# A change to a kernel

A Trainium2 kernel in raw Bass. Each change is traced through the code before it is run; then its result is given, and at the end why.

## The inputs

From the reference program:

~~~python
kernel_name = 'mk_dlrm_tower_d1_rec_r8_3f83d3'
~~~

The reference program's inputs, by name, type and shape:

~~~text
dense_ctx: float32 [1024, 16]
ids: int32 [1024, 32]
tbl_0: float32 [12500, 64]
tbl_1: float32 [125000, 64]
tbl_2: float32 [125000, 64]
tbl_3: float32 [1250, 64]
tbl_4: float32 [1250, 64]
tbl_5: float32 [125000, 64]
tbl_6: float32 [1000, 64]
tbl_7: float32 [1250, 64]
tbl_8: float32 [12500, 64]
tbl_9: float32 [12500, 64]
tbl_10: float32 [12500, 64]
tbl_11: float32 [1000, 64]
tbl_12: float32 [1250, 64]
tbl_13: float32 [1250, 64]
tbl_14: float32 [1250, 64]
tbl_15: float32 [12500, 64]
tbl_16: float32 [1000, 64]
tbl_17: float32 [1000, 64]
tbl_18: float32 [1250, 64]
tbl_19: float32 [1000, 64]
tbl_20: float32 [1000, 64]
tbl_21: float32 [1000, 64]
tbl_22: float32 [1000, 64]
tbl_23: float32 [1250, 64]
tbl_24: float32 [12500, 64]
tbl_25: float32 [1250, 64]
tbl_26: float32 [1250, 64]
tbl_27: float32 [12500, 64]
tbl_28: float32 [1250, 64]
tbl_29: float32 [1250, 64]
tbl_30: float32 [1000, 64]
tbl_31: float32 [1000, 64]
W_top1: float32 [208, 512]
b_top1: float32 [512]
W_top2: float32 [512, 256]
b_top2: float32 [256]
W_top3: float32 [256, 1]
L0_rec_W1: float32 [128, 1024]
L0_rec_b1: float32 [128]
L0_rec_W2: float32 [128, 2048]
L0_rec_b2: float32 [128]
~~~

## The kernel

This version passes the check below.

~~~python
from contextlib import ExitStack
import concourse.bass as bass
from concourse import mybir
F32 = mybir.dt.float32
F32R = mybir.dt.float32r
BF16 = mybir.dt.bfloat16
I32 = mybir.dt.int32
U32 = mybir.dt.uint32
ALU = mybir.AluOpType
ACT = mybir.ActivationFunctionType
AX_X = mybir.AxisListType.X
P = 128
FIELDS = 32
D = 64
NB = 1024
TILES = NB // P
DD = 4
N = DD * P
PER_TILE = D // DD
CHUNKS = TILES * PER_TILE
HID = 64
CIN = 128
DENSE = 16
TOP1, TOP2 = 512, 256
PARTS = 3
YS, XS = 4, 4
BETA = (31, 30, 16, 13)
B16 = 2
SPLIT = XS - 1
E_WHOLE = 3
WHOLE_RING = 10
RAW_RING = 10
PART_RING = 10
WHOLE = (YS - 1) + YS + E_WHOLE
L1_AT = YS - 1
PARTS_AFTER = 7
Y_FROM = (2, 3, 4)
L1_AFTER = (3, 3, 4, 4)
PAIRS = (YS - 1) * SPLIT + 1
GATHER_IN = PER_TILE - 3
EMB_TILES = 2
MT1, MT2 = TOP1 // P, TOP2 // P
HALF = 512
def whole_before(c):
    return c * WHOLE + YS
def dlrm_tower(nc, dense, ids, tables, W_top1, b_top1, W_top2, b_top2, W_top3,
               W1a, W1b, b1, W2, b2, identity, select, out):
    with ExitStack() as ctx:
        def sb(name, shape, dt=F32):
            return ctx.enter_context(nc.sbuf_tensor(name, shape, dt))
        def sem(name):
            return ctx.enter_context(nc.semaphore(name))
        idx = sb("idx", [P, TILES, FIELDS], I32)
        idxs = sb("idxs", [P, FIELDS], I32)
        land = sb("land", [P, FIELDS, D])
        emb = sb("emb", [P, FIELDS, EMB_TILES * D])
        ident = sb("ident", [P, P])
        sel = sb("sel", [PARTS * FIELDS, YS + 1, P], BF16)
        identb = sb("identb", [P, P], BF16)
        w1t = sb("w1t", [P, YS + 1, CIN])
        w2t = sb("w2t", [P, YS * XS, CIN])
        w16h = sb("w16h", [P, CIN], F32R)
        w16l = sb("w16l", [P, CIN], F32R)
        bias1 = sb("bias1", [P, 1])
        bias2 = sb("bias2", [P, 1])
        parts = sb("parts", [P, DD, PARTS, FIELDS], BF16)
        rest = sb("rest", [P, DD, FIELDS])
        stack = sb("stack", [PARTS * FIELDS, 2, N], BF16)
        bsb = sb("bsb", [P, 2, N])
        w2h = sb("w2h", [P, PAIRS, CIN], F32R)
        w2l = sb("w2l", [P, PAIRS, CIN], F32R)
        whole = sb("whole", [P, WHOLE_RING, N])
        raw = sb("raw", [P, RAW_RING, N])
        high = sb("high", [P, PART_RING, N], F32R)
        low = sb("low", [P, PART_RING, N], F32R)
        xr = sb("xr", [P, 2, XS, N])
        raw16 = sb("raw16", [FIELDS, N])
        p16 = sb("p16", [P, N], F32R)
        d1 = sb("d1", [P, N])
        d2 = sb("d2", [P, N])
        z1 = sb("z1", [P, TILES * N])
        z2 = sb("z2", [P, TILES * N])
        za = sb("za", [P, NB])
        zb = xr[:, 0, 0:NB // N, :].rearrange("p r n -> p (r n)")
        zo = raw[:, 0:NB // N, :].rearrange("p r n -> p (r n)")
        wt1 = sb("wt1", [P, 2, TOP1])
        wt2 = sb("wt2", [P, MT1, TOP2])
        wt3 = sb("wt3", [P, MT2])
        bt1 = sb("bt1", [P, MT1])
        bt2 = sb("bt2", [P, MT2])
        ysb = land[0:1, :, :].rearrange("p f d -> p (f d)")[:, 0:NB]
        h1, h2 = whole[:, 0:MT1, :], whole[:, MT1:MT1 + MT2, :]
        w1s = whole[:, WHOLE_RING - 3, :].rearrange("p (j o) -> p j o", o=CIN)
        sel32 = whole[0:PARTS * FIELDS, WHOLE_RING - 2:, :].rearrange("p r n -> p (r n)")[:, 0:(YS + 1) * P]\
            .rearrange("p (j n) -> p j n", n=P)
        ybank = ctx.enter_context(nc.psum_tensor("ybank", [P, YS + 1, N], F32))
        misc = ctx.enter_context(nc.psum_tensor("misc", [P, N], F32))
        acc2 = ctx.enter_context(nc.psum_tensor("acc2", [P, 2, N], F32))
        misc_b = misc[:, :].bitcast(BF16)
        def ytile(j, parity):
            return ybank[:, YS if j == 0 and parity else j, :]
        s_idx = sem("s_idx")
        s_const = sem("s_const")
        s_w = sem("s_w")
        s_top = sem("s_top")
        s_gath = sem("s_gath")
        s_rows = sem("s_rows")
        s_idxs = sem("s_idxs")
        s_zero = sem("s_zero")
        s_cast = sem("s_cast")
        s_w1 = sem("s_w1")
        s_w2 = sem("s_w2")
        s_hi = sem("s_hi")
        s_rest = sem("s_rest")
        s_mid = sem("s_mid")
        s_parts = sem("s_parts")
        s_tp = sem("s_tp")
        s_stack = sem("s_stack")
        s_bgen = sem("s_bgen")
        s_b = sem("s_b")
        s_y = sem("s_y")
        s_whole = sem("s_whole")
        s_raw16 = sem("s_raw16")
        s_high16 = sem("s_high16")
        s_p16 = sem("s_p16")
        s_raw = sem("s_raw")
        s_high = sem("s_high")
        s_low = sem("s_low")
        s_wused = sem("s_wused")
        s_sum1 = sem("s_sum1")
        s_pused = sem("s_pused")
        s_x = sem("s_x")
        s_shuf = sem("s_shuf")
        s_d1 = sem("s_d1")
        s_d2 = sem("s_d2")
        s_z1 = sem("s_z1")
        s_z2 = sem("s_z2")
        s_sumd = sem("s_sumd")
        s_zf = sem("s_zf")
        s_mm = sem("s_mm")
        s_act = sem("s_act")
        s_out = sem("s_out")
        block = ctx.enter_context(nc.Block())
        @block.sync
        def _(sp):
            sp.dma_start(idx[:, :, :], ids.rearrange("(t p) f -> p t f", p=P)).then_inc(s_idx, 16)
            sp.dma_start(ident[:, :], identity).then_inc(s_const, 16)
            sp.dma_start(sel32[:, :, :], select.rearrange("p (j n) -> p j n", n=P)).then_inc(s_const, 16)
            sp.dma_start(w1t[:, :, :], W1a.rearrange("p (t o) -> p t o", o=CIN)).then_inc(s_w, 16)
            sp.dma_start(w1s[:, :, :], W1b.rearrange("p (t o) -> p t o", o=CIN)).then_inc(s_w, 16)
            sp.dma_start(w2t[:, :, :], W2.rearrange("p (t o) -> p t o", o=CIN)).then_inc(s_w, 16)
            sp.dma_start(bias1[:, :], b1).then_inc(s_w, 16)
            sp.dma_start(bias2[:, :], b2).then_inc(s_w, 16)
            sp.wait_ge(s_zero, 3)
            z_rows = HID + CIN
            sp.dma_start(wt1[HID:P, 0, :], W_top1[0:HID, :]).then_inc(s_top, 16)
            sp.dma_start(wt1[:, 1, :], W_top1[HID:z_rows, :]).then_inc(s_top, 16)
            sp.dma_start(wt1[0:DENSE, 0, :], W_top1[z_rows:z_rows + DENSE, :]).then_inc(s_top, 16)
            sp.dma_start(wt2[:, :, :], W_top2.rearrange("(k p) n -> p k n", p=P)).then_inc(s_top, 16)
            sp.dma_start(wt3[:, :], W_top3).then_inc(s_top, 16)
            sp.dma_start(bt1[:, :], b_top1).then_inc(s_top, 16)
            sp.dma_start(bt2[:, :], b_top2).then_inc(s_top, 16)
            sp.dma_start(za[0:DENSE, :], dense).then_inc(s_top, 16)
            for t in range(EMB_TILES):
                sp.wait_ge(s_gath, 16 * FIELDS * (t + 1))
                sp.dma_start(emb[:, :, t * D:(t + 1) * D], land[:, :, :]).then_inc(s_rows, 16)
            with sp.Fori(EMB_TILES, TILES) as t:
                sp.wait_ge(s_gath, t * (16 * FIELDS) + 16 * FIELDS)
                sp.wait_ge(s_parts, t * PER_TILE - PER_TILE)
                sp.dma_start(emb[:, :, bass.ds(t % EMB_TILES * D, D)], land[:, :, :]).then_inc(s_rows, 16)
            sp.wait_ge(s_act, 2 * (MT1 + MT2 + 1))
            sp.dma_start(out.rearrange("b o -> o b"), ysb[0:1, :]).then_inc(s_out, 16)
            sp.wait_ge(s_out, 16)
        @block.gpsimd
        def _(pool):
            def gather(f):
                nc.gpsimd.indirect_dma_start(
                    land[:, f, :], None, tables[f],
                    bass.IndirectOffsetOnAxis(idxs[:, f:f + 1].bitcast(U32), 0)).then_inc(s_gath, 16)
            def next_rows(t):
                nc.gpsimd.tensor_copy(idxs[:, :], idx[:, t, :] if isinstance(t, int) else
                                      idx[:, bass.ds(t, 1), :].rearrange("p t f -> p (t f)")).then_inc(s_idxs, 1)
            def low_parts(c, tiles):
                for i in tiles:
                    pool.wait_ge(s_high, c * PAIRS + i + 1)
                    if not (isinstance(c, int) and c == 0 and i < PART_RING):
                        pool.wait_ge(s_pused, c * PAIRS + (i + 1 - PART_RING))
                    nc.gpsimd.tensor_tensor(low[:, i % PART_RING, :], raw[:, i % RAW_RING, :],
                                            high[:, i % PART_RING, :].bitcast(F32), ALU.subtract)\
                      .then_inc(s_low, 1)
            def iteration(c, fields):
                low_parts(c, range(PAIRS))
                for f in fields:
                    gather(f)
            pool.wait_ge(s_idx, 16)
            next_rows(0)
            pool.wait_ge(s_idxs, 1)
            for f in range(FIELDS):
                gather(f)
            def share(g):
                return range(min(g, GATHER_IN) * FIELDS // GATHER_IN, min(g + 1, GATHER_IN) * FIELDS // GATHER_IN)
            pool.wait_ge(s_rows, 16)
            next_rows(1)
            pool.wait_ge(s_idxs, 2)
            for g in range(PER_TILE):
                iteration(g, share(g))
            with pool.Fori(1, TILES - 1) as t:
                pool.wait_ge(s_rows, t * 16 + 16)
                next_rows(t + 1)
                pool.wait_ge(s_idxs, t + 2)
                for g in range(PER_TILE):
                    iteration(t * PER_TILE + g, share(g))
            with pool.Fori(CHUNKS - PER_TILE, CHUNKS) as c:
                iteration(c, ())
        def transpose_parts(pe, c):
            pe.wait_ge(s_parts, c + 1)
            for dd in range(DD):
                last = nc.tensor.transpose(misc_b[0:PARTS * FIELDS, dd * P:(dd + 1) * P],
                                           parts[:, dd, :, :].rearrange("p k f -> p (k f)"), identb[:, :])
            last.then_inc(s_tp, 1)
        def make_y(j, parity):
            nc.tensor.matmul(ytile(j, parity), sel[:, j, :], stack[:, parity, :],
                             start=True, stop=True).then_inc(s_y, 1)
        def make_b(pe, c, parity):
            pe.wait_ge(s_stack, c + 1)
            nc.tensor.matmul(misc[:, :], sel[:, YS, :], stack[:, parity, :],
                             start=True, stop=True).then_inc(s_bgen, 1)
        def use_whole(pe, before, k, psum, weights, start, stop=False):
            pe.wait_ge(s_whole, before + k + 1)
            nc.tensor.matmul(psum, weights, whole[:, (k - L1_AT) % WHOLE_RING, :], start=start, stop=stop)\
              .then_inc(s_wused, 1)
        def use_p16(pe, c):
            pe.wait_ge(s_p16, c + 1)
            nc.tensor.matmul(misc[:, :], w16h[:, :], p16[:, :], start=False, stop=False)
            nc.tensor.matmul(misc[:, :], w16l[:, :], p16[:, :], start=False, stop=True).then_inc(s_sum1, 1)
        def use_split(pe, c, k, psum, last=False):
            slot = k % PART_RING
            pe.wait_ge(s_high, c * PAIRS + k + 1)
            nc.tensor.matmul(psum, w2h[:, k, :], high[:, slot, :], start=False, stop=False)
            nc.tensor.matmul(psum, w2l[:, k, :], high[:, slot, :], start=False, stop=False)
            pe.wait_ge(s_low, c * PAIRS + k + 1)
            nc.tensor.matmul(psum, w2h[:, k, :], low[:, slot, :], start=False, stop=last)\
              .then_inc(s_pused, 1)
        @block.tensor
        def _(pe):
            pe.wait_ge(s_const, 32)
            pe.wait_ge(s_w, 16 * 5)
            pe.wait_ge(s_w1, 2)
            pe.wait_ge(s_w2, 6)
            pe.wait_ge(s_cast, 2)
            transpose_parts(pe, 0)
            make_b(pe, 0, 0)
            for j in range(YS):
                make_y(j, 0)
            pe.wait_ge(s_b, 1)
            for j in range(YS):
                use_whole(pe, -L1_AT, L1_AT + j, misc[:, :], w1t[:, j, :], start=(j == 0))
            use_p16(pe, 0)
            def use_last(c, parity):
                use_split(pe, c, PAIRS - 1, acc2[:, parity, :], last=True)
            def next_parts(c):
                pe.wait_ge(s_x, 2 * c)
                pe.wait_ge(s_d1, c)
                transpose_parts(pe, c)
            next_parts(1)
            def iteration(c, parity, last=False, last2=False, first=False):
                at = whole_before(c)
                sum2 = acc2[:, parity, :]
                if not last:
                    make_b(pe, c + 1, 1 - parity)
                    make_y(0, 1 - parity)
                if not first:
                    use_last(c - 1, 1 - parity)
                for j in range(1, YS):
                    if j == 1 and not (isinstance(c, int) and c < 2):
                        pe.wait_ge(s_d2, c - 1)
                    use_whole(pe, at, j - 1, sum2, w2t[:, j * XS, :], start=(j == 1))
                for j in range(1, YS):
                    for a in range(1, XS):
                        k = (j - 1) * SPLIT + a - 1
                        if not last:
                            if k in Y_FROM:
                                turn = Y_FROM.index(k) + 1
                                pe.wait_ge(s_raw, c * PAIRS + turn * SPLIT)
                                make_y(turn, 1 - parity)
                        use_split(pe, c, k, sum2)
                        if not last and k in L1_AFTER:
                            for i in [i for i in range(YS) if L1_AFTER[i] == k]:
                                if i == 0:
                                    pe.wait_ge(s_b, c + 2)
                                use_whole(pe, at, L1_AT + i, misc[:, :], w1t[:, i, :], start=(i == 0))
                            if k == L1_AFTER[-1]:
                                use_p16(pe, c + 1)
                        if not (last or last2) and k == PARTS_AFTER:
                            next_parts(c + 2)
                for a in range(E_WHOLE):
                    use_whole(pe, at, L1_AT + (0 if last else YS) + a, sum2, w2t[:, a, :], start=False)
            iteration(0, 0, first=True)
            iteration(1, 1)
            with pe.Fori(2, CHUNKS - 3, 2) as c:
                iteration(c, 0)
                iteration(c + 1, 1)
            iteration(CHUNKS - 2, 0, last2=True)
            iteration(CHUNKS - 1, 1, last=True)
            use_last(CHUNKS - 1, 1)
            pe.wait_ge(s_top, 16 * 8)
            n = 0
            for half in range(NB // HALF):
                cols = slice(half * HALF, (half + 1) * HALF)
                pe.wait_ge(s_zf, 2 * (half + 1))
                for m in range(MT1):
                    if n >= YS:
                        pe.wait_ge(s_act, n - YS + 1)
                    for k, z in enumerate((za, zb)):
                        last = nc.tensor.matmul(ybank[:, n % YS, :], wt1[:, k, m * P:(m + 1) * P], z[:, cols],
                                                start=(k == 0), stop=(k == 1))
                    last.then_inc(s_mm, 1)
                    n += 1
                for m in range(MT2):
                    pe.wait_ge(s_act, n)
                    for k in range(MT1):
                        last = nc.tensor.matmul(ybank[:, n % YS, :], wt2[:, k, m * P:(m + 1) * P],
                                                h1[:, k, :], start=(k == 0), stop=(k == MT1 - 1))
                    last.then_inc(s_mm, 1)
                    n += 1
                pe.wait_ge(s_act, n)
                for k in range(MT2):
                    last = nc.tensor.matmul(ybank[0:1, n % YS, :], wt3[:, k:k + 1], h2[:, k, :],
                                            start=(k == 0), stop=(k == MT2 - 1))
                last.then_inc(s_mm, 1)
                n += 1
        def chunk_rows(c):
            return emb[:, :, bass.ds(c % (EMB_TILES * PER_TILE) * DD, DD)].rearrange("p f d -> p d f")
        def split_high(act, c):
            act.wait_ge(s_rows, c // PER_TILE * 16 + 16)
            act.wait_ge(s_tp, c)
            nc.scalar.copy(parts[:, :, 0, :], chunk_rows(c)).then_inc(s_hi, 1)
        def split_middle(act, c):
            act.wait_ge(s_rest, c + 1)
            nc.scalar.copy(parts[:, :, 1, :], rest[:, :, :]).then_inc(s_mid, 1)
        def copy_stack(act, c, parity):
            act.wait_ge(s_tp, c + 1)
            nc.scalar.copy(stack[:, parity, :], misc_b[0:PARTS * FIELDS, 0:N]).then_inc(s_stack, 1)
        def copy_b(act, c, parity):
            act.wait_ge(s_bgen, c + 1)
            nc.scalar.copy(bsb[:, parity, :], misc[:, :]).then_inc(s_b, 1)
        def high_part(act, c, i):
            act.wait_ge(s_raw, c * PAIRS + i + 1)
            if not (isinstance(c, int) and c == 0 and i < PART_RING):
                act.wait_ge(s_pused, c * PAIRS + (i + 1 - PART_RING))
            nc.scalar.copy(high[:, i % PART_RING, :], raw[:, i % RAW_RING, :]).then_inc(s_high, 1)
        def high16(act, c):
            act.wait_ge(s_raw16, c + 1)
            if not (isinstance(c, int) and c == 0):
                act.wait_ge(s_sum1, c)
            nc.scalar.copy(p16[0:FIELDS, :], raw16[:, :]).then_inc(s_high16, 1)
        def relu_x(act, c, parity):
            act.wait_ge(s_sum1, c + 1)
            for half in range(2):
                nc.scalar.activation(xr[half * HID:(half + 1) * HID, parity, 0, :], misc[0:HID, :], ACT.Relu,
                                     bias=bias1[0:HID, :]).then_inc(s_x, 1)
        def relu_direct(act, c, parity):
            if parity == 0 and not (isinstance(c, int) and c == 0):
                act.wait_ge(s_z1, c // 2)
            nc.scalar.activation(d1[0:HID, :] if parity else d1[HID:P, :], misc[HID:P, :], ACT.Relu, bias=bias1[HID:P, :]).then_inc(s_d1, 1)
        def relu2(act, c, parity):
            act.wait_ge(s_pused, c * PAIRS + PAIRS)
            if not (isinstance(c, int) and c == 0):
                act.wait_ge(s_z2, c)
            nc.scalar.activation(d2[:, :], acc2[:, parity, :], ACT.Relu, bias=bias2[:, :]).then_inc(s_d2, 1)
        @block.scalar
        def _(act):
            act.wait_ge(s_const, 32)
            nc.scalar.copy(identb[:, :], ident[:, :]).then_inc(s_cast, 1)
            nc.scalar.copy(sel[:, :, :], sel32[:, :, :]).then_inc(s_cast, 1)
            act.wait_ge(s_w, 16 * 5)
            act.wait_ge(s_rows, 16)
            nc.scalar.copy(parts[:, :, 0, :], emb[:, :, 0:DD].rearrange("p f d -> p d f")).then_inc(s_hi, 1)
            split_middle(act, 0)
            copy_stack(act, 0, 0)
            copy_b(act, 0, 0)
            high16(act, 0)
            split_high(act, 1)
            split_middle(act, 1)
            relu_x(act, 0, 0)
            relu_direct(act, 0, 0)
            copy_stack(act, 1, 1)
            def iteration(c, parity, last1=False, last2=False, first=False):
                for i in range(PAIRS):
                    high_part(act, c, i)
                    if i == 1 and not last2:
                        split_high(act, c + 2)
                    if i == 2 and not first:
                        relu2(act, c - 1, 1 - parity)
                    if i == 0 and not last1:
                        copy_b(act, c + 1, 1 - parity)
                    if i == 8 and not last1:
                        high16(act, c + 1)
                    if i == 8 and not last2:
                        split_middle(act, c + 2)
                if not last1:
                    relu_x(act, c + 1, 1 - parity)
                    relu_direct(act, c + 1, 1 - parity)
                if not last2:
                    copy_stack(act, c + 2, parity)
            iteration(0, 0, first=True)
            iteration(1, 1)
            with act.Fori(2, CHUNKS - 3, 2) as c:
                iteration(c, 0)
                iteration(c + 1, 1)
            iteration(CHUNKS - 2, 0, last2=True)
            iteration(CHUNKS - 1, 1, last1=True, last2=True)
            relu2(act, CHUNKS - 1, 1)
            act.wait_ge(s_top, 16 * 8)
            n = 0
            for half in range(NB // HALF):
                cols = slice(half * HALF, (half + 1) * HALF)
                for m in range(MT1):
                    act.wait_ge(s_mm, n + 1)
                    nc.scalar.activation(h1[:, m, :], ybank[:, n % YS, :], ACT.Relu,
                                         bias=bt1[:, m:m + 1]).then_inc(s_act, 1)
                    n += 1
                for m in range(MT2):
                    act.wait_ge(s_mm, n + 1)
                    nc.scalar.activation(h2[:, m, :], ybank[:, n % YS, :], ACT.Relu,
                                         bias=bt2[:, m:m + 1]).then_inc(s_act, 1)
                    n += 1
                act.wait_ge(s_mm, n + 1)
                nc.scalar.copy(ysb[0:1, cols], ybank[0:1, n % YS, :]).then_inc(s_act, 1)
                n += 1
        def split_rest(dve, c):
            dve.wait_ge(s_hi, c + 1)
            nc.vector.tensor_tensor(rest[:, :, :], chunk_rows(c), parts[:, :, 0, :], ALU.subtract)\
              .then_inc(s_rest, 1)
        def split_low(dve, c):
            dve.wait_ge(s_mid, c + 1)
            nc.vector.tensor_tensor(parts[:, :, 2, :], rest[:, :, :], parts[:, :, 1, :], ALU.subtract)\
              .then_inc(s_parts, 1)
        def make_whole(dve, before, k, y, x, wait=True):
            if wait:
                dve.wait_ge(s_wused, before + k + 1 - WHOLE_RING)
            nc.vector.tensor_tensor(whole[:, (k - L1_AT) % WHOLE_RING, :], y, x, ALU.mult).then_inc(s_whole, 1)
        def products1(dve, c, parity, before, k, first=False):
            dve.wait_ge(s_b, c + 1)
            for j in range(YS):
                dve.wait_ge(s_y, YS * c + j + 1)
                if j == 0:
                    rows = slice(B16 * FIELDS, (B16 + 1) * FIELDS)
                    nc.vector.tensor_tensor(raw16[:, :], ytile(0, parity)[0:FIELDS, :], bsb[rows, parity, :],
                                            ALU.mult).then_inc(s_raw16, 1)
                if j == 2:
                    dve.wait_ge(s_high16, c + 1)
                    nc.vector.tensor_tensor(p16[FIELDS:2 * FIELDS, :], raw16[:, :], p16[0:FIELDS, :].bitcast(F32),
                                            ALU.subtract).then_inc(s_p16, 1)
                make_whole(dve, before, k + j, ytile(j, parity), bsb[:, parity, :],
                           wait=not isinstance(c, int) or c > 1)
        def make_split(dve, c, k, y, x):
            if not (isinstance(c, int) and c == 0 and k < RAW_RING):
                dve.wait_ge(s_low, c * PAIRS + (k + 1 - RAW_RING))
            nc.vector.tensor_tensor(raw[:, k % RAW_RING, :], y, x, ALU.mult).then_inc(s_raw, 1)
        def add_z(dve, c, z, d, ready, done, before):
            dve.wait_ge(ready, c + 1)
            if not isinstance(c, int) or before > 0:
                dve.wait_ge(done, before)
            here = z[:, bass.ds(c // PER_TILE * N, N)]
            nc.vector.tensor_tensor(here, here, d[:, :], ALU.add).then_inc(done, 1)
        @block.vector
        def _(dve):
            nc.vector.memset(p16[:, :].bitcast(F32), 0.0).then_inc(s_zero, 1)
            nc.vector.memset(za[:, :], 0.0).then_inc(s_zero, 1)
            nc.vector.memset(wt1[:, 0, :], 0.0).then_inc(s_zero, 1)
            nc.vector.memset(z1[:, :], 0.0).then_inc(s_zero, 1)
            nc.vector.memset(z2[:, :], 0.0).then_inc(s_zero, 1)
            dve.wait_ge(s_w, 16 * 5)
            nc.vector.tensor_tensor(w1t[:, 1:YS, :], w1t[:, 1:YS, :], w1s[:, 1:YS, :], ALU.add).then_inc(s_w1, 1)
            nc.vector.tensor_tensor(w1t[:, 0, :], w1t[:, 0, :], w1s[:, 0, :], ALU.add).then_inc(s_w1, 1)
            triples = w2t[:, XS:, :].rearrange("p (j a) o -> p j (a o)", a=XS)[:, :, CIN:]
            in_order = [(w[:, 0:PAIRS - 1, :].rearrange("p (j a) o -> p j (a o)", a=SPLIT), w[:, PAIRS - 1, :])
                        for w in (w2h, w2l)]
            sources = (triples, w2t[:, XS - 1, :], w1t[:, YS, :])
            highs, lows = in_order[0] + (w16h[:, :],), in_order[1] + (w16l[:, :],)
            for high_w, w in zip(highs, sources):
                nc.vector.tensor_copy(high_w, w).then_inc(s_w2, 1)
            dve.wait_ge(s_w2, 3)
            for low_w, high_w, w in zip(lows, highs, sources):
                nc.vector.tensor_tensor(low_w, w, high_w.bitcast(F32), ALU.subtract).then_inc(s_w2, 1)
            split_rest(dve, 0)
            split_low(dve, 0)
            dve.wait_ge(s_zero, 5)
            products1(dve, 0, 0, -L1_AT, L1_AT, first=True)
            split_rest(dve, 1)
            split_low(dve, 1)
            def iteration(c, parity, last1=False, last2=False, first=False):
                at = whole_before(c)
                dve.wait_ge(s_x, 2 * c + 2)
                dve.wait_ge(s_y, YS * c + YS)
                def shuffle(a):
                    nc.vector.stream_shuffle(xr[:, parity, a, :], xr[:, parity, 0, :],
                                             [(i + a) % FIELDS for i in range(FIELDS)]).then_inc(s_shuf, 1)
                for j in range(1, YS):
                    if j == YS - 1:
                        shuffle(1)
                    make_whole(dve, at, j - 1, ytile(j, parity), xr[:, parity, 0, :], wait=not first)
                for j in range(1, YS):
                    for a in range(1, XS):
                        if j == 1:
                            if a + 1 < XS:
                                shuffle(a + 1)
                            dve.wait_ge(s_shuf, c * SPLIT + a)
                        make_split(dve, c, (j - 1) * SPLIT + a - 1, ytile(j, parity), xr[:, parity, a, :])
                    if j == 2 and not last2:
                        split_rest(dve, c + 2)
                if not last1:
                    products1(dve, c + 1, 1 - parity, at, L1_AT)
                make_split(dve, c, PAIRS - 1, ytile(0, parity), xr[:, parity, XS - 1, :])
                if parity:
                    add_z(dve, c, z1, d1, s_d1, s_z1, c // 2)
                if not first:
                    add_z(dve, c - 1, z2, d2, s_d2, s_z2, c - 1)
                if not last2:
                    split_low(dve, c + 2)
                skip = 0 if last1 else YS
                for a in range(E_WHOLE):
                    make_whole(dve, at, L1_AT + skip + a, ytile(0, parity), xr[:, parity, a, :])
            iteration(0, 0, first=True)
            iteration(1, 1)
            with dve.Fori(2, CHUNKS - 3, 2) as c:
                iteration(c, 0)
                iteration(c + 1, 1)
            iteration(CHUNKS - 2, 0, last2=True)
            iteration(CHUNKS - 1, 1, last1=True, last2=True)
            def sum_d(z, rows, out, to, half):
                wide = slice(half * HALF * DD, (half + 1) * HALF * DD)
                return nc.vector.tensor_reduce(
                    out[to, half * HALF:(half + 1) * HALF].rearrange("p (t b) -> p t b", b=P),
                    z[rows, wide].rearrange("p (t d b) -> p t b d", d=DD, b=P), AX_X, ALU.add)
            direct, other = slice(HID, P), slice(0, HID)
            dve.wait_ge(s_low, CHUNKS * PAIRS)
            for half in range(NB // HALF):
                cols = slice(half * HALF, (half + 1) * HALF)
                if half:
                    add_z(dve, CHUNKS - 1, z2, d2, s_d2, s_z2, CHUNKS - 1)
                dve.wait_ge(s_z1, CHUNKS // 2)
                sum_d(z1, direct, za, direct, half).then_inc(s_sumd, 1)
                sum_d(z1, other, zo, direct, half).then_inc(s_sumd, 1)
                dve.wait_ge(s_sumd, 2 * half + 2)
                nc.vector.tensor_tensor(za[direct, cols], za[direct, cols], zo[direct, cols], ALU.add)\
                  .then_inc(s_zf, 1)
                dve.wait_ge(s_z2, CHUNKS if half else CHUNKS - 1)
                sum_d(z2, slice(0, P), zb, slice(0, P), half).then_inc(s_zf, 1)
def kernel(**inputs):
    import numpy as np
    import concourse.bacc as bacc
    from concourse.bass_utils import run_bass_kernel_spmd
    select = np.zeros((PARTS * FIELDS, YS + 1, 4, FIELDS), np.float32)
    for j in range(YS + 1):
        for q in range(4):
            turn = BETA[q] if j == YS else 4 * j + 16 * (q // 2)
            for i in range(FIELDS):
                select[(i + turn) % FIELDS::FIELDS, j, q, i] = 1.0
    def pair_rows(q, i, j, a):
        y = (i + 4 * j + 16 * (q // 2)) % FIELDS
        return (32 * (q % 2) + (i + a) % FIELDS, y)
    q, i = (v.reshape(-1) for v in np.meshgrid(np.arange(4), np.arange(FIELDS), indexing="ij"))
    w1 = np.asarray(inputs["L0_rec_W1"]).reshape(CIN, FIELDS, FIELDS)
    w2 = np.asarray(inputs["L0_rec_W2"]).reshape(CIN, HID, FIELDS)
    w1a = np.zeros((P, YS + 1, CIN), w1.dtype)
    w1b = np.zeros((P, YS, CIN), w1.dtype)
    for j in range(YS):
        y, b = (i + 4 * j + 16 * (q // 2)) % FIELDS, (i + np.array(BETA)[q]) % FIELDS
        w1a[:, j], w1b[:, j] = w1[:, y, b].T, w1[:, b, y].T
    w1b[B16 * FIELDS:(B16 + 1) * FIELDS, 0] = 0
    first = np.arange(FIELDS)
    for half in range(2):
        w1a[half * FIELDS:(half + 1) * FIELDS, YS] = w1[:, first, (first + 16) % FIELDS].T
    w2p = np.stack([w2[(slice(None), *pair_rows(q, i, j, a))].T for j in range(YS) for a in range(XS)], axis=1)
    arrays = {f"tbl_{f}": np.ascontiguousarray(inputs[f"tbl_{f}"]) for f in range(FIELDS)}
    for name in ("ids", "W_top1", "W_top2"):
        arrays[name] = np.ascontiguousarray(inputs[name])
    arrays["dense"] = np.ascontiguousarray(np.asarray(inputs["dense_ctx"]).T)
    for name, parts in (("b_top1", MT1), ("b_top2", MT2), ("W_top3", MT2), ("L0_rec_b1", 1), ("L0_rec_b2", 1)):
        arrays[name] = np.ascontiguousarray(np.asarray(inputs[name]).reshape(parts, P).T)
    arrays["W1a"], arrays["W1b"], arrays["W2"] = w1a.reshape(P, -1), w1b.reshape(P, -1), w2p.reshape(P, -1)
    arrays["identity"] = np.eye(P, dtype=np.float32)
    arrays["select"] = select.reshape(PARTS * FIELDS, (YS + 1) * P)
    nc = bacc.Bacc("TRN2", target_bir_lowering=False, num_devices=1)
    aps = {name: nc.dram_tensor(f"in_{name}", a.shape, mybir.dt.from_np(a.dtype), kind="ExternalInput").ap()
           for name, a in arrays.items()}
    out = nc.dram_tensor("out", (NB, 1), F32, kind="ExternalOutput").ap()
    dlrm_tower(nc, aps["dense"], aps["ids"], [aps[f"tbl_{f}"] for f in range(FIELDS)],
               aps["W_top1"], aps["b_top1"], aps["W_top2"], aps["b_top2"], aps["W_top3"],
               aps["W1a"], aps["W1b"], aps["L0_rec_b1"], aps["W2"], aps["L0_rec_b2"],
               aps["identity"], aps["select"], out)
    r = run_bass_kernel_spmd(nc, [{f"in_{name}": a for name, a in arrays.items()}], core_ids=[0])
    return r.results[0]["out"]
~~~

## The check

Each version is built for the chip and then run in the instruction-level simulator with its race detector on. The run must end, and the outputs must be finite and agree with the reference within bounds. A version can fail by a data race, a semaphore race, a deadlock, NaN or inf, wrong values, a read of memory that it has not written, or a refusal by the build. The simulator fills memory that was never written with NaN and refuses most reads of bytes that still belong to an earlier tile.

## Change 1, to the kernel above

~~~diff
--- before.py
+++ after.py
@@ -26,17 +26,18 @@
 YS, XS = 4, 4
 BETA = (31, 30, 16, 13)
 B16 = 2
-SPLIT = XS - 1
+SPLITS = ((1, 0), (1, 1), (1, 2), (1, 3), (2, 1), (2, 2), (2, 3), (3, 1), (3, 2), (3, 3), (0, 3))
+PAIRS = len(SPLITS)
+LAST_OF = (None, 3, 6, 9)
 E_WHOLE = 3
-WHOLE_RING = 10
-RAW_RING = 10
-PART_RING = 10
-WHOLE = (YS - 1) + YS + E_WHOLE
-L1_AT = YS - 1
-PARTS_AFTER = 7
-Y_FROM = (2, 3, 4)
-L1_AFTER = (3, 3, 4, 4)
-PAIRS = (YS - 1) * SPLIT + 1
+WHOLE = 2 + YS + E_WHOLE
+WHOLE_RING = 9
+RAW_RING = 11
+PART_RING = 11
+L1_AT = 2
+PARTS_AFTER = 8
+Y_FROM = (None, 4, 5, 6)
+L1_AFTER = (4, 4, 5, 5)
 GATHER_IN = PER_TILE - 3
 EMB_TILES = 2
 MT1, MT2 = TOP1 // P, TOP2 // P
@@ -65,7 +66,8 @@
         bias2 = sb("bias2", [P, 1])
         parts = sb("parts", [P, DD, PARTS, FIELDS], BF16)
         rest = sb("rest", [P, DD, FIELDS])
-        stack = sb("stack", [PARTS * FIELDS, 2, N], BF16)
+        stack_raw = sb("stack_raw", [P, 2, N], BF16)
+        stack = stack_raw[0:PARTS * FIELDS, :, :]
         bsb = sb("bsb", [P, 2, N])
         w2h = sb("w2h", [P, PAIRS, CIN], F32R)
         w2l = sb("w2l", [P, PAIRS, CIN], F32R)
@@ -74,7 +76,9 @@
         high = sb("high", [P, PART_RING, N], F32R)
         low = sb("low", [P, PART_RING, N], F32R)
         xr = sb("xr", [P, 2, XS, N])
-        raw16 = sb("raw16", [FIELDS, N])
+        at_low, at_high = slice(64, 96), slice(96, P)
+        in16 = slice(64, P)
+        raw16 = stack_raw[at_high, :, :].rearrange("p s n -> p (s n)").bitcast(F32)
         p16 = sb("p16", [P, N], F32R)
         d1 = sb("d1", [P, N])
         d2 = sb("d2", [P, N])
@@ -82,7 +86,7 @@
         z2 = sb("z2", [P, TILES * N])
         za = sb("za", [P, NB])
         zb = xr[:, 0, 0:NB // N, :].rearrange("p r n -> p (r n)")
-        zo = raw[:, 0:NB // N, :].rearrange("p r n -> p (r n)")
+        zo = xr[:, 0, NB // N:, :].rearrange("p r n -> p (r n)")
         wt1 = sb("wt1", [P, 2, TOP1])
         wt2 = sb("wt2", [P, MT1, TOP2])
         wt3 = sb("wt3", [P, MT2])
@@ -151,7 +155,7 @@
             sp.dma_start(w2t[:, :, :], W2.rearrange("p (t o) -> p t o", o=CIN)).then_inc(s_w, 16)
             sp.dma_start(bias1[:, :], b1).then_inc(s_w, 16)
             sp.dma_start(bias2[:, :], b2).then_inc(s_w, 16)
-            sp.wait_ge(s_zero, 3)
+            sp.wait_ge(s_zero, 2)
             z_rows = HID + CIN
             sp.dma_start(wt1[HID:P, 0, :], W_top1[0:HID, :]).then_inc(s_top, 16)
             sp.dma_start(wt1[:, 1, :], W_top1[HID:z_rows, :]).then_inc(s_top, 16)
@@ -231,8 +235,8 @@
               .then_inc(s_wused, 1)
         def use_p16(pe, c):
             pe.wait_ge(s_p16, c + 1)
-            nc.tensor.matmul(misc[:, :], w16h[:, :], p16[:, :], start=False, stop=False)
-            nc.tensor.matmul(misc[:, :], w16l[:, :], p16[:, :], start=False, stop=True).then_inc(s_sum1, 1)
+            nc.tensor.matmul(misc[:, :], w16h[in16, :], p16[in16, :], start=False, stop=False)
+            nc.tensor.matmul(misc[:, :], w16l[in16, :], p16[in16, :], start=False, stop=True).then_inc(s_sum1, 1)
         def use_split(pe, c, k, psum, last=False):
             slot = k % PART_RING
             pe.wait_ge(s_high, c * PAIRS + k + 1)
@@ -246,7 +250,7 @@
             pe.wait_ge(s_const, 32)
             pe.wait_ge(s_w, 16 * 5)
             pe.wait_ge(s_w1, 2)
-            pe.wait_ge(s_w2, 6)
+            pe.wait_ge(s_w2, 10)
             pe.wait_ge(s_cast, 2)
             transpose_parts(pe, 0)
             make_b(pe, 0, 0)
@@ -271,28 +275,25 @@
                     make_y(0, 1 - parity)
                 if not first:
                     use_last(c - 1, 1 - parity)
-                for j in range(1, YS):
-                    if j == 1 and not (isinstance(c, int) and c < 2):
-                        pe.wait_ge(s_d2, c - 1)
-                    use_whole(pe, at, j - 1, sum2, w2t[:, j * XS, :], start=(j == 1))
-                for j in range(1, YS):
-                    for a in range(1, XS):
-                        k = (j - 1) * SPLIT + a - 1
-                        if not last:
-                            if k in Y_FROM:
-                                turn = Y_FROM.index(k) + 1
-                                pe.wait_ge(s_raw, c * PAIRS + turn * SPLIT)
-                                make_y(turn, 1 - parity)
-                        use_split(pe, c, k, sum2)
-                        if not last and k in L1_AFTER:
-                            for i in [i for i in range(YS) if L1_AFTER[i] == k]:
-                                if i == 0:
-                                    pe.wait_ge(s_b, c + 2)
-                                use_whole(pe, at, L1_AT + i, misc[:, :], w1t[:, i, :], start=(i == 0))
-                            if k == L1_AFTER[-1]:
-                                use_p16(pe, c + 1)
-                        if not (last or last2) and k == PARTS_AFTER:
-                            next_parts(c + 2)
+                if not (isinstance(c, int) and c < 2):
+                    pe.wait_ge(s_d2, c - 1)
+                for j in range(2, YS):
+                    use_whole(pe, at, j - 2, sum2, w2t[:, j * XS, :], start=(j == 2))
+                for k in range(PAIRS - 1):
+                    if not last and k in Y_FROM:
+                        j = Y_FROM.index(k)
+                        pe.wait_ge(s_raw, c * PAIRS + (LAST_OF[j] + 1))
+                        make_y(j, 1 - parity)
+                    use_split(pe, c, k, sum2)
+                    if not last and k in L1_AFTER:
+                        for i in [i for i in range(YS) if L1_AFTER[i] == k]:
+                            if i == 0:
+                                pe.wait_ge(s_b, c + 2)
+                            use_whole(pe, at, L1_AT + i, misc[:, :], w1t[:, i, :], start=(i == 0))
+                        if k == L1_AFTER[-1]:
+                            use_p16(pe, c + 1)
+                    if not (last or last2) and k == PARTS_AFTER:
+                        next_parts(c + 2)
                 for a in range(E_WHOLE):
                     use_whole(pe, at, L1_AT + (0 if last else YS) + a, sum2, w2t[:, a, :], start=False)
             iteration(0, 0, first=True)
@@ -353,7 +354,7 @@
             act.wait_ge(s_raw16, c + 1)
             if not (isinstance(c, int) and c == 0):
                 act.wait_ge(s_sum1, c)
-            nc.scalar.copy(p16[0:FIELDS, :], raw16[:, :]).then_inc(s_high16, 1)
+            nc.scalar.copy(p16[at_high, :], raw16).then_inc(s_high16, 1)
         def relu_x(act, c, parity):
             act.wait_ge(s_sum1, c + 1)
             for half in range(2):
@@ -446,11 +447,11 @@
                 dve.wait_ge(s_y, YS * c + j + 1)
                 if j == 0:
                     rows = slice(B16 * FIELDS, (B16 + 1) * FIELDS)
-                    nc.vector.tensor_tensor(raw16[:, :], ytile(0, parity)[0:FIELDS, :], bsb[rows, parity, :],
+                    nc.vector.tensor_tensor(raw16, ytile(0, parity)[0:FIELDS, :], bsb[rows, parity, :],
                                             ALU.mult).then_inc(s_raw16, 1)
                 if j == 2:
                     dve.wait_ge(s_high16, c + 1)
-                    nc.vector.tensor_tensor(p16[FIELDS:2 * FIELDS, :], raw16[:, :], p16[0:FIELDS, :].bitcast(F32),
+                    nc.vector.tensor_tensor(p16[at_low, :], raw16, p16[at_high, :].bitcast(F32),
                                             ALU.subtract).then_inc(s_p16, 1)
                 make_whole(dve, before, k + j, ytile(j, parity), bsb[:, parity, :],
                            wait=not isinstance(c, int) or c > 1)
@@ -466,7 +467,6 @@
             nc.vector.tensor_tensor(here, here, d[:, :], ALU.add).then_inc(done, 1)
         @block.vector
         def _(dve):
-            nc.vector.memset(p16[:, :].bitcast(F32), 0.0).then_inc(s_zero, 1)
             nc.vector.memset(za[:, :], 0.0).then_inc(s_zero, 1)
             nc.vector.memset(wt1[:, 0, :], 0.0).then_inc(s_zero, 1)
             nc.vector.memset(z1[:, :], 0.0).then_inc(s_zero, 1)
@@ -474,19 +474,19 @@
             dve.wait_ge(s_w, 16 * 5)
             nc.vector.tensor_tensor(w1t[:, 1:YS, :], w1t[:, 1:YS, :], w1s[:, 1:YS, :], ALU.add).then_inc(s_w1, 1)
             nc.vector.tensor_tensor(w1t[:, 0, :], w1t[:, 0, :], w1s[:, 0, :], ALU.add).then_inc(s_w1, 1)
-            triples = w2t[:, XS:, :].rearrange("p (j a) o -> p j (a o)", a=XS)[:, :, CIN:]
-            in_order = [(w[:, 0:PAIRS - 1, :].rearrange("p (j a) o -> p j (a o)", a=SPLIT), w[:, PAIRS - 1, :])
-                        for w in (w2h, w2l)]
-            sources = (triples, w2t[:, XS - 1, :], w1t[:, YS, :])
-            highs, lows = in_order[0] + (w16h[:, :],), in_order[1] + (w16l[:, :],)
-            for high_w, w in zip(highs, sources):
-                nc.vector.tensor_copy(high_w, w).then_inc(s_w2, 1)
-            dve.wait_ge(s_w2, 3)
-            for low_w, high_w, w in zip(lows, highs, sources):
-                nc.vector.tensor_tensor(low_w, w, high_w.bitcast(F32), ALU.subtract).then_inc(s_w2, 1)
+            runs = [(0, XS, XS), (LAST_OF[1] + 1, 2 * XS + 1, 3), (LAST_OF[2] + 1, 3 * XS + 1, 3), (PAIRS - 1, XS - 1, 1)]
+            for to, t, size in runs:
+                nc.vector.tensor_copy(w2h[:, to:to + size, :], w2t[:, t:t + size, :]).then_inc(s_w2, 1)
+            nc.vector.tensor_copy(w16h[in16, :], w1t[in16, YS, :]).then_inc(s_w2, 1)
+            dve.wait_ge(s_w2, len(runs) + 1)
+            for to, t, size in runs:
+                nc.vector.tensor_tensor(w2l[:, to:to + size, :], w2t[:, t:t + size, :],
+                                        w2h[:, to:to + size, :].bitcast(F32), ALU.subtract).then_inc(s_w2, 1)
+            nc.vector.tensor_tensor(w16l[in16, :], w1t[in16, YS, :], w16h[in16, :].bitcast(F32),
+                                    ALU.subtract).then_inc(s_w2, 1)
             split_rest(dve, 0)
             split_low(dve, 0)
-            dve.wait_ge(s_zero, 5)
+            dve.wait_ge(s_zero, 4)
             products1(dve, 0, 0, -L1_AT, L1_AT, first=True)
             split_rest(dve, 1)
             split_low(dve, 1)
@@ -497,18 +497,17 @@
                 def shuffle(a):
                     nc.vector.stream_shuffle(xr[:, parity, a, :], xr[:, parity, 0, :],
                                              [(i + a) % FIELDS for i in range(FIELDS)]).then_inc(s_shuf, 1)
-                for j in range(1, YS):
-                    if j == YS - 1:
-                        shuffle(1)
-                    make_whole(dve, at, j - 1, ytile(j, parity), xr[:, parity, 0, :], wait=not first)
-                for j in range(1, YS):
-                    for a in range(1, XS):
-                        if j == 1:
-                            if a + 1 < XS:
-                                shuffle(a + 1)
-                            dve.wait_ge(s_shuf, c * SPLIT + a)
-                        make_split(dve, c, (j - 1) * SPLIT + a - 1, ytile(j, parity), xr[:, parity, a, :])
-                    if j == 2 and not last2:
+                make_split(dve, c, 0, ytile(1, parity), xr[:, parity, 0, :])
+                make_whole(dve, at, 0, ytile(2, parity), xr[:, parity, 0, :], wait=not first)
+                shuffle(1)
+                make_whole(dve, at, 1, ytile(3, parity), xr[:, parity, 0, :], wait=not first)
+                for k, (j, a) in enumerate(SPLITS[1:-1], 1):
+                    if j == 1:
+                        if a + 1 < XS:
+                            shuffle(a + 1)
+                        dve.wait_ge(s_shuf, c * (XS - 1) + a)
+                    make_split(dve, c, k, ytile(j, parity), xr[:, parity, a, :])
+                    if k == LAST_OF[2] and not last2:
                         split_rest(dve, c + 2)
                 if not last1:
                     products1(dve, c + 1, 1 - parity, at, L1_AT)
@@ -535,7 +534,6 @@
                     out[to, half * HALF:(half + 1) * HALF].rearrange("p (t b) -> p t b", b=P),
                     z[rows, wide].rearrange("p (t d b) -> p t b d", d=DD, b=P), AX_X, ALU.add)
             direct, other = slice(HID, P), slice(0, HID)
-            dve.wait_ge(s_low, CHUNKS * PAIRS)
             for half in range(NB // HALF):
                 cols = slice(half * HALF, (half + 1) * HALF)
                 if half:
@@ -571,8 +569,8 @@
         w1a[:, j], w1b[:, j] = w1[:, y, b].T, w1[:, b, y].T
     w1b[B16 * FIELDS:(B16 + 1) * FIELDS, 0] = 0
     first = np.arange(FIELDS)
-    for half in range(2):
-        w1a[half * FIELDS:(half + 1) * FIELDS, YS] = w1[:, first, (first + 16) % FIELDS].T
+    for part in (2, 3):
+        w1a[part * FIELDS:(part + 1) * FIELDS, YS] = w1[:, first, (first + 16) % FIELDS].T
     w2p = np.stack([w2[(slice(None), *pair_rows(q, i, j, a))].T for j in range(YS) for a in range(XS)], axis=1)
     arrays = {f"tbl_{f}": np.ascontiguousarray(inputs[f"tbl_{f}"]) for f in range(FIELDS)}
     for name in ("ids", "W_top1", "W_top2"):
~~~

### Trace

1. The diff, in order.
- Constants: `SPLITS` has 11 pairs, so `PAIRS` = 11. `LAST_OF` = (None, 3, 6, 9). `WHOLE` = 9, `WHOLE_RING` = 9, `RAW_RING` and `PART_RING` = 11, `L1_AT` = 2. `PARTS_AFTER` = 8, `Y_FROM` = (None, 4, 5, 6), `L1_AFTER` = (4, 4, 5, 5).
- Buffers: `stack_raw` spans 128 partitions, with `stack` on 0-95 and `raw16` as an F32 view of 96-127. `zo` moves from `raw` to `xr[:, 0, 2:4]`.
- SP: `s_zero` wait 3 to 2.
- PE: `use_p16` contracts partitions 64-127. `s_w2` wait 6 to 10. The iteration has two leading wholes and one flat loop over splits.
- ACT: `high16` writes `p16[96:128]`.
- DVE: `raw16` and `p16[64:96]` operands; the `p16` memset is gone; weights are split by `runs`; `s_zero` wait 5 to 4; the iteration is reordered; the final `s_low` wait is gone.
- Host: `w1a[:, YS]` rows move to 64-127.

2. SBUF space, bytes per partition. idx 1024, idxs 128, land 8192, emb 16384, ident 512, sel 1280, identb 256, w1t 2560, w2t 8192: 38528. w16h and w16l 1024, biases 8, parts 768, rest 512, stack_raw 2048, bsb 4096: 46984. w2h and w2l 11264: 58248. whole 18432: 76680. raw, high, low 3 x 22528: 144264. xr 16384, p16, d1, d2 6144: 166792. z1, z2 32768, za 4096, wt1 4096, wt2 4096, small ones 32: 211880. The usable size in the Trainium skill's SBUF page, about 208 KiB, is 212992. About 1.1 KB remains, so it fits, closely.

3. `raw16` view: 2 x 512 BF16 is 2048 bytes, which is 512 F32. `stack` readers and `copy_stack` stay on partitions 0-95, so the halves are disjoint. In the subtraction, both SBUF inputs, `raw16` and `p16[at_high]`, start in quadrant 3, which avoids the mixed-quadrant case. The multiply has one PSUM and one SBUF input. `p16` rows 96-127 come from ACT and 64-95 from DVE; PE reads only `in16`, so the removed memset leaves no unwritten read. The matmul starts at partition 64 with 64 rows, a 32-aligned row group. Weights at 64-127 match the host's parts 2 and 3.

4. Zero semaphore: the remaining memsets are za, wt1, z1, z2, four in all. `wait_ge(s_zero, 2)` covers za and wt1, and the DVE wait of 4 covers the rest.

5. Weight runs: (0,4,4), (4,9,3), (7,13,3), (10,3,1). These give turns j=1 with a=0..3, j=2 with a=1..3, j=3 with a=1..3, and (0,3), matching `SPLITS`. Five copies, a wait for 5, five subtractions: PE's 10 is reached.

6. Does the ring of 9 wholes collide? Initial products (before = -2, k = 2..5) take slots 0-3. Chunk 0 has at = 4: k=0,1 take slots 7, 8; k=2..5 slots 0-3; k=6..8 slots 4-6. Slots 0-3 are rewritten without a wait in chunk 0, but DVE has passed `wait_ge(s_x, 2)`, which follows `s_sum1` and hence the first four matmuls. Chunk 1, k=0 waits for `s_wused` >= 13+1-9 = 5, the use of the previous slot 7. Closed. `w1s` is slot 6, `sel32` slots 7-8; both are read before chunk 0's overwrites, since `s_y` follows PE's `s_w1` and `s_cast` waits.

7. Raw and part rings equal `PAIRS`, so slots stay consistent across chunks. DVE waits for `s_low` of the same k one chunk earlier. Y bank reuse: y1 waits for `s_raw` >= 11c+4, y2 for 11c+7, y3 for 11c+10. These follow the last DVE reads of banks 1, 2, 3.

8. Can PE get each first-layer product before it needs it? In `iteration(0, 0, first=True)`, `s_y` is 4 from the prologue. `make_y(0, 1)` makes it 5. The flat loop runs k=0..3 with nothing extra.
- k=4: `j = Y_FROM.index(k)` is 1. PE waits for `s_raw` >= 4 and `make_y(1, 1)` makes `s_y` 6. After the split, i=0 and i=1: `use_whole(pe, at, L1_AT + i, ...)` waits for `s_whole` >= 4+2+0+1 = 7, then 8.
- k=5: j = 2, wait for `s_raw` >= 7, `make_y(2, 1)`, `s_y` = 7. After the split, i=2 waits for `s_whole` >= 9 and i=3 for `s_whole` >= 10.
- k=6: y3 would be issued here, making `s_y` 8.

9. The DVE side of that: `s_whole` is 4 from the prologue, then 5 and 6 from the leading wholes. Splits 0..9 follow; their ring waits are skipped for chunk 0 because k < 11. `products1(dve, 1, 1, 4, 2)` waits for `s_b` >= 2 (`copy_b(act, 1, 1)` after high part 0, from `make_b` already issued). For j=0 it waits for `s_y` >= 5, for j=1 6, for j=2 7, raising `s_whole` to 7, 8, 9. The j=2 step also waits for `s_high16` >= 2. ACT issues that after high part 8, which needs only `s_raw` >= 9 and no `s_pused` in chunk 0, so it completes. For j=3 it waits for `s_y` >= 4*1+3+1 = 8.

10. Is there another source for either count? `s_y` is incremented only in `make_y`, and its next call is PE's at k=6, behind the wait for `s_whole` >= 10. `s_whole` is incremented only in `make_whole`, whose next call on DVE is behind `s_y` >= 8; the later `E_WHOLE` products come after it. PE waits for DVE and DVE for PE. The kernel before the change had y3 before split 4 and its use after split 4, so y3 preceded the wait. Here y3 sits before split 6 while `L1_AFTER[3]` is 5. The cycle depends on no timing.

11. Remaining places. `PARTS_AFTER` = 8 lies past the block. `zo` in `xr` parity 0: its last readers are DVE's own in chunk 126, and `s_shuf` waits cover the shuffles' writes; the removed `s_low` wait protected `raw` from the old `zo`, now gone. `zb` uses disjoint rows 0-1 of the same parity.

12. Weighing: operands, space, weight runs and ring reuse close. The first-chunk cycle between `s_whole` >= 10 on PE and `s_y` >= 8 on DVE is certain on every schedule, and no earlier race was found before that point. The forecast is a deadlock in chunk 0.

Verdict before the run: it deadlocks (chance of passing: 2 in 100).

### Result

The version deadlocked.

~~~text
DeadlockException: Deadlock detected!
simulate(): machine quiescent with 45 timeline(s) still parked — deadlock:
  core 0 I-227: parked on SemWait { wait: SyncWait { sync_type: semaphore, id: 125, ant_name: Some("s_high"), wait_mode: sem_ge_imm, wait_value: Some(11), wait_reg: None }, receive_overhead_ns: 35 }
  core 0 I-2371: parked on SemWait { wait: SyncWait { sync_type: semaphore, id: 120, ant_name: Some("s_whole"), wait_mode: sem_ge_imm, wait_value: Some(10), wait_reg: None }, receive_overhead_ns: 29 }
  core 0 I-3067: parked on SemWait { wait: SyncWait { sync_type: semaphore, id: 124, ant_name: Some("s_raw"), wait_mode: sem_ge_imm, wait_value: S
~~~

## Trying a fix

Step 10 found this fault. I-2371, parked on `s_whole` at 10, is PE's `use_whole` for i=3 after split 5; the cut message leaves DVE's `s_y` wait unprinted. The repair must place y3 first, so `L1_AFTER` moves one split later, keeping each bank's `s_raw` guard.

~~~diff
--- before.py
+++ after.py
@@ -38,5 +38,5 @@
 PARTS_AFTER = 8
 Y_FROM = (None, 4, 5, 6)
-L1_AFTER = (4, 4, 5, 5)
+L1_AFTER = (5, 5, 6, 6)
 GATHER_IN = PER_TILE - 3
 EMB_TILES = 2
~~~

PE now issues y3 before split 6, so DVE can reach `s_whole` 10 before PE asks for it. The 10 in `s_raw` for y3 needs only splits 0 to 9, and `s_p16` follows `high16` after high part 8. `next_parts` still comes later, at split 8. The order of uses, ring counts and space stay unchanged. The remaining risk is a fault past chunk 0, such as the 64-row matmul or the final sums, that the deadlock hid. Chance of passing: 88 in 100.

The patched version passed the check.

The run confirms that moving `L1_AFTER` ends the deadlock, with finite outputs that agree with the reference; the patched version was not run on a chip. The patch cures the fault and keeps the change's layout. It also delays the uses i=0, 1 and 2 by one split, which the cycle did not require: `L1_AFTER = (4, 4, 5, 6)` or `Y_FROM = (None, 3, 4, 5)` would also break it by the code, neither run. Two statements of the try are too broad. The order of uses is unchanged only within each ring: in PE's queue the uses i=0 and 1 now follow split 5, and i=2 and 3 follow split 6. The 64-row matmul is not first met past chunk 0: `use_p16(pe, 0)` ran in the prologue, and the deadlock hid the comparison of its values.

## Why change 1 failed

The rule comes from the code: a wait whose only increment lies behind it, through another engine's wait, cannot end. PE runs its queue in order, so y3 has to be issued no later than the split after which its product is used. Before the change, `Y_FROM = (2, 3, 4)` and `L1_AFTER = (3, 3, 4, 4)` ensured that. A chip would hang too (not run), since the cycle depends on no timing.

The trace in hindsight. One detail of step 9 is false: DVE makes split 0 before the two leading wholes, and only splits 1 to 9 follow them; no count changes by it. Steps 8 to 10 decided the case, and step 10's comparison with the earlier constants holds.

The result itself does not test the space total of step 2 beyond the build going through. The pass of the patched version, in which only `L1_AFTER` differs, supports steps 3 to 7 and 11 in the simulator, namely the operands, weight runs, ring reuse and the removed `s_low` wait. It settles nothing about the chip.

To carry over. When the positions at which an in-order queue produces and uses a value are retuned as separate constants, check for every index that the producing position comes no later than the use, counting the other engine's semaphore through one chunk.
